# A change to a kernel

A Trainium2 kernel in raw Bass. Each change is traced through the code before it is run; then its result is given, and at the end why.

## The inputs

From the reference program:

~~~python
kernel_name = 'mk_gnn_resnorm_d4_gnn_r8_4d13f4'
~~~

The reference program's inputs, by name, type and shape:

~~~text
x: float32 [6250, 128]
src: int32 [100000]
dst: int32 [100000]
edge_attr_128: float32 [100000, 128]
edge_type_4: int32 [100000]
L0_gnn_W: float32 [4, 128, 128]
L0_gnn_att_vectors: float32 [5, 4, 64]
L0_gnn_confounder_probs: float32 [5]
L0_gnn_edge_importance: float32 [4]
L0_gnn_bias: float32 [128]
L1_gnn_Ws: float32 [3, 128, 128]
L1_gnn_Wd: float32 [3, 128, 128]
L1_gnn_att_s: float32 [3, 4, 32]
L1_gnn_att_d: float32 [3, 4, 32]
L1_gnn_b: float32 [3, 128]
L2_gnn_u: float32 [1, 64]
L2_gnn_w1a: float32 [256, 256]
L2_gnn_b1a: float32 [256]
L2_gnn_w1b: float32 [256, 256]
L2_gnn_b1b: float32 [256]
L2_gnn_w1c: float32 [256, 256]
L2_gnn_b1c: float32 [256]
L2_gnn_w2a: float32 [384, 256]
L2_gnn_b2a: float32 [256]
L2_gnn_w2b: float32 [256, 128]
L2_gnn_b2b: float32 [128]
L3_gnn_weight: float32 [128, 128]
~~~

## The kernel

This version passes the check below. Parts that the changes do not touch are left out, as marked.

~~~python
import concourse.bass as bass
from concourse import mybir
from contextlib import ExitStack
P = 128
N, E, D = 6250, 100000, 128
NT = -(-N // P)
NTP = NT + 1
NPAD = NTP * P
EC = -(-E // (28 * P)) * 28
EPAD = EC * P
H, C, K5, T4 = 4, 32, 5, 4
S = 4
B = 4
U = 2 * B
WIN = 32
IPC = WIN // S
# ... lines 17 to 23 stand in the diff
CL = 60
# ... lines 25 to 27 left out
REC = 20
# ... lines 29 to 33 left out
HID = 256
W2 = 2 * A0
OWN = D + T4 * H * K5
def gnn(nc, xT, src, dst, windows, edge_windows, W0, W0T, attI, attJ, probs, importance, bias0,
        Ws, WsT, Wd, WdT, attS, attD, bias1, w1a, b1a, w1b, b1b, w1c, b1c, w2a, b2a, w2b, b2b,
        w3T, out):
    fp32, bf16, i32, u32, u16 = (mybir.dt.float32, mybir.dt.bfloat16, mybir.dt.int32, mybir.dt.uint32,
                                     mybir.dt.uint16)
    ALU, ACT, AX = mybir.AluOpType, mybir.ActivationFunctionType, mybir.AxisListType
    ds = bass.ds
    V, A, PE, G = nc.vector, nc.scalar, nc.tensor, nc.gpsimd
# ... lines 45 to 51 left out
    tab1_d = [dram(f"table_layer1_{i}", [NPAD, A1], fp32) for i in range(3)]
# ... lines 53 to 56 left out
    with top:
        def sb(name, shape, dt=fp32, ctx=top):
            return ctx.enter_context(nc.sbuf_tensor(name, shape, dt))
        def pb(name, shape, dt=fp32, ctx=top):
            return ctx.enter_context(nc.psum_tensor(name, shape, dt))
        live = []
        def sem(name):
            live.append(nc.alloc_semaphore(name=name))
            return live[-1]
# ... lines 66 to 69 left out
        def bc(ap, axis, n):
            v = ap.unsqueeze(axis)
            shape = list(v.shape)
            shape[axis] = n
            return v.to_broadcast(shape)
        def flat(ap):
            return ap.rearrange("p a c -> p (a c)")
        xr = sb("xr", [P, NTP, D])
        ident = sb("ident", [P, P])
        identb = sb("identb", [P, P], bf16)
        nid = sb("nid", [P, NTP], i32)
# ... lines 81 to 86 stand in the diff
        strict = sb("strict", [P, P])
# ... lines 88 to 92 left out
        bias = sb("bias", [P, 4, D])
        with ExitStack() as ph:
# ... lines 95 to 105 left out
            CB = QG * IPC
            pool1 = sb("pool1", [P, 2 * 2 * CB * REC + 2 * 2 * (CB + IPC) * REC + 2 * QG * 2 * WIN], fp32, ph)
            pool2 = sb("pool2", [P, NTP * OWN], fp32, ph)
            behind, at = carve(pool1, 0, [CL, NT])
            of_cls, at = carve(pool1, at, [CL, NT])
            up_to, at = carve(pool1, at, [CL, NT])
            val, at1 = carve(pool1, at, [NT, 3, NT])
# ... lines 113 to 120 stand in the diff
                for half in range(2):
                    c, at = carve(pool1, at, [CB, REC], i32)
                    cbuf[v].append(c)
            fbuf = []
            for v in range(2):
                fbuf.append([])
                for half in range(2):
                    c, at = carve(pool1, at, [CB + IPC, REC], i32)
                    fbuf[v].append(c)
            we = []
# ... lines 131 to 147 stand in the diff
            oneH = [sb(f"oneH{i}", [P, NT, STEP], bf16, ph) for i in range(2)]
            ones = sb("ones", [P, P], fp32, ph)
            zerob = sb("zerob", [P, P], bf16, ph)
            upto = sb("upto", [P, P], fp32, ph)
            nrev = sb("nrev", [P, NT], fp32, ph)
# ... lines 153 to 158 left out
            strictb = sb("strictb", [P, P], bf16, ph)
# ... lines 160 to 167 stand in the diff
            dmax = sb("dmax", [NT, 1], fp32, ph)
            cnti = sb("cnti", [NT, 2], i32, ph)
# ... lines 170 to 190 left out
            totals = sb("totals", [1, 2], fp32, ph)
            tripi = sb("tripi", [1, 2], i32, ph)
# ... lines 193 to 199 left out
            aJ = sb("aJ", [P, H * K5], fp32, ph)
# ... lines 201 to 207 stand in the diff
                stage.append(c)
                c, at = carve(flat(xr[:, :, :]), at, [OWN])
                stageN.append(c)
            histp = pb("histp", [P, 512], fp32, ph)
            misc = pb("misc", [P, 512], fp32, ph)
            cnt = [pb(f"cnt{w}", [P, 512], fp32, ph) for w in range(2)]
# ... lines 214 to 220 stand in the diff
            wp = sem("score_weights_done")
            w_ok = sem("score_weights_copied")
# ... lines 223 to 230 left out
            hist_done = sem("hist_done")
# ... lines 232 to 250 left out
            rec_out = sem("records_stored")
# ... lines 252 to 258 stand in the diff
            blank = sem("buffers_blank")
            ex = sem("probs_exp_ready")
            own0_out = sem("own_parts_stored")
            xr_ok = sem("own_rows_copied")
            NCONST = 20
            r0 = flat(rhs0[:, :, :])
            block = ph.enter_context(nc.Block())
            def rounds_of(eng):
# ... lines 267 to 275 stand in the diff
                                (bias[:, 1:4, :], bias1.partition_broadcast(P)),
# ... lines 277 to 291 stand in the diff
                        to = sp.value_load(base_q[v][0:1, 0:1], min_val=0, max_val=GMAX - CB)
# ... lines 293 to 298 stand in the diff
                for half, d in enumerate((rec_d, rec0_d)):
                    sp.dma_start(d[:, ds(end, PADI), :], padr[half][:, :, :]).then_inc(rec_out, 16)
                sp.wait_ge(xr_ok, 1)
                sp.dma_start(own0_d, xown[:, :, D:OWN]).then_inc(own0_out, 16)
# ... lines 303 to 308 left out
            def _(pool):
# ... lines 310 to 360 left out
                for j in range(NT):
                    G.indirect_dma_start(out=xown[:, j, :], out_offset=None, in_=node0_d,
                                         in_offset=bass.IndirectOffsetOnAxis(
# ... lines 364 to 390 stand in the diff
                dve.wait_ge(hist_done, 1)
                V.tensor_copy(degIn[:, :], histp[:, 0:NT])
                dve.drain()
                V.tensor_scalar(rsn[:, :], degIn[:, :], float(CL - 1), -1.0, ALU.min, ALU.mult).then_inc(degs, 1)
# ... lines 395 to 437 left out
                last.then_inc(ranks, 1)
                dve.wait_ge(ordered, 1)
                V.tensor_copy(infos[:, :, :], misc[:, 0:2 * NT].rearrange("p (w j) -> p w j", w=2)).then_inc(info_ok, 1)
                V.tensor_copy(nid[:, 0:NT], misc[:, 2 * NT:3 * NT])
# ... lines 442 to 447 stand in the diff
# ... lines 448 to 464 left out
# ... lines 465 to 471 stand in the diff
                V.tensor_scalar(late[:, 0:1], starts[:, 1:2], float(WIN), None, ALU.mult)
# ... lines 473 to 475 left out
                V.drain().then_inc(trips_ok, 1)
# ... lines 477 to 563 left out
                with dve.Fori(0, n) as i:
                    records(i, 0)
                    choose(i + 1, nxt, True)
# ... lines 567 to 573 stand in the diff
# ... lines 574 to 576 left out
# ... lines 577 to 600 stand in the diff
                    at = slice(j * P, (j + 1) * P)
                    for q, (bank, cols, op) in enumerate(((tabp[0], W2, r0[:, 0:W2]), (tabp[1], W2, r0[:, W2:2 * W2]),
                                                          (ownp, OWN, rhsN[:, :]))):
# ... lines 604 to 615 stand in the diff
                for c in counted:
# ... lines 617 to 623 left out
                for l in range(3):
# ... lines 625 to 636 stand in the diff
                PE.matmul(misc[:, NT:2 * NT], ones[:, :], degIn[:, :], start=True, stop=True).then_inc(prefix, 1)
                pe.wait_ge(cls_ok, 1)
                for q in range(CL // CLS):
                    if q:
                        pe.wait_ge(cls_use, q)
# ... lines 642 to 648 stand in the diff
                    last = PE.matmul(misc[:, 0:3 * NT], one_lo[:, j, :], val[:, j, :, :].rearrange("p w j -> p (w j)"),
                                     start=(j == 0), stop=(j == NT - 1))
                last.then_inc(ordered, 1)
# ... lines 652 to 657 left out
                PE.matmul(misc[:, 2:4], ones[0:NT, :], cntf[:, :], start=True, stop=True).then_inc(ends_ps, 1)
                def select(i):
                    pe.wait_ge(sel_ok, i + 1)
                    for w in range(5):
                        last = PE.matmul(misc[:, w * 2 * QG:(w + 1) * 2 * QG], sel_l[:, w, :], oneq[:, :],
# ... lines 663 to 682 stand in the diff
                v = wps[:, 0:160].rearrange("p (t w) -> p t w", t=T4)
                A.activation(rhs0[:, :, D:A0], v[:, :, 0:20], ACT.Copy)
# ... lines 685 to 691 stand in the diff
                                                          (tabp[1], W2, stage[j % STG][:, W2:2 * W2]),
# ... lines 693 to 701 stand in the diff
                        for q in range(QG):
                            r = act.value_load(place_q[v][0:1, q:q + 1], min_val=0, max_val=CB)
                            for half in range(2):
                                last = A.activation(
                                    fbuf[v][half][:, ds(r, IPC), :].rearrange("p u w -> p (u w)").bitcast(u16),
                                    cbuf[v][half][:, q * IPC:(q + 1) * IPC, :].rearrange("p u w -> p (u w)").bitcast(u16),
# ... lines 708 to 713 stand in the diff
            return eng.value_load(trips[0:1, 0:1], min_val=1, max_val=GMAX // U - 3)
        fresh_semaphores()
        h = sb("h", [P, NTP, D])
        def node_table(tag, frm, rhs, pieces, stage, table, source=None):
            with ExitStack() as ph:
# ... lines 719 to 776 left out
                def _(pool):
# ... lines 778 to 782 left out
                    for j in range(NTP):
                        pool.wait_ge(staged, j + 2)
                        G.indirect_dma_start(out=table, out_offset=bass.IndirectOffsetOnAxis(
# ... lines 786 to 792 stand in the diff
            with ExitStack() as ph:
# ... lines 794 to 809 left out
# ... lines 810 to 816 stand in the diff
# ... lines 817 to 823 left out
                summed = sem(f"products_summed_{tag}")
                carried = sem(f"sum_before_shrunk_{tag}")
                z_ok = sem(f"exponential_sums_ready_{tag}")
# ... lines 827 to 832 stand in the diff
                @block.sync
                def _(sp):
                    def fetch(i, b):
# ... lines 836 to 847 left out
                        for u in range(B):
# ... lines 849 to 854 stand in the diff
                            sp.dma_start(sum_d[s][0:NPAD, :].rearrange("(r p) c -> p r c", p=P),
                                         bc(blank, 1, NTP)).then_inc(zeroed, 16)
# ... lines 857 to 865 left out
                def _(pool):
                    def gather(i, b):
                        pool.wait_ge(rec_in[b], (i + 1) * 16 * NREC)
                        for u in range(B):
                            pool.wait_ge(prods, (i * 2 + b) * B + u + 1)
                            pool.sem_inc(gate_p, 1)
                            for s in range(S):
                                at = (idx[b][:, u, s:s + 1] if T > 1 else
                                      rec[b][:, u, R_SRC + s:R_SRC + s + 1]).bitcast(u32)
# ... lines 875 to 880 stand in the diff
# ... lines 881 to 884 left out
                def _(act):
# ... lines 886 to 901 left out
                    with act.Fori(0, n) as i:
                        for b in range(2):
# ... lines 904 to 911 left out
                            for u in range(B):
                                act.wait_ge(carried, k * B + u + 1)
                                act.wait_ge(kept, k * B + u + 2 * B)
                                keep(js[u], run_z[b][:, :, u], sums[b][u - 1] if u else sums[1 - b][B - 1])
                    j = act.value_load(tile[1][0:1, B:B + 1], min_val=0, max_val=NT)
                    act.wait_ge(summed, n * U + 4)
                    act.wait_ge(kept, n * U + 2 * B)
# ... lines 919 to 937 stand in the diff
# ... lines 938 to 1013 left out
                    def weights(k, b):
# ... lines 1015 to 1024 left out
                        V.tensor_tensor_scan(run_z[b][:, :, :].rearrange("p l u -> p (l u)"),
                                             shrink[b][:, 0, :, :].rearrange("p l u -> p (l u)"),
                                             item_z[:, :, :].rearrange("p l u -> p (l u)"), 0.0, ALU.mult, ALU.add
# ... lines 1028 to 1033 stand in the diff
                    n = turns(dve)
# ... lines 1035 to 1040 left out
                    dve.drain()
# ... lines 1042 to 1050 stand in the diff
                            weights(k, b)
# ... lines 1052 to 1059 left out
                            weigh(k, b, 3)
# ... lines 1061 to 1066 stand in the diff
            def vector(dve):
# ... lines 1068 to 1087 left out
        with ExitStack() as att:
            SUMS0 = NTP * T4 * H * (C + 1)
            ROOM0 = NTP * T4 * A0
            big = sb("big", [P, max(ROOM0, SUMS0 + U * S * A0)], fp32, att)
# ... lines 1092 to 1102 left out
            def scratch(T):
                hf = flat(h[:, :, :])
                n = S * T * D
                prod = [hf[:, v * n:(v + 1) * n].rearrange("p (s w) -> p s w", s=S) for v in range(2)]
                zt = hf[:, 2 * n:2 * n + B * S * T4 * H * K5].rearrange(
                    "p (u s w) -> p u s w", u=B, s=S) if T > 1 else None
                return prod, zt
# ... lines 1110 to 1140 left out
                def _(act):
                    ln_s(act)
# ... lines 1143 to 1146 left out
            for b in range(2):
                v, at = room(at, B, S, A1)
# ... lines 1149 to 1164 stand in the diff
                        V.tensor_scalar(s1, a[:, :, :, C], 1e-16, None, ALU.add)
# ... lines 1166 to 1176 left out
                        else:
# ... lines 1178 to 1183 stand in the diff
                            ln_s(act)
# ... lines 1185 to 1200 left out
                def _(sp):
                    for to, frm in ((w1[:, :, :], w1a), (w2[:, :, :], w1b), (w3[:, :, :], w1c), (w4[:, :, :], w2a),
                                    (w5[:, :, :], w2b), (ba[:, :], b1a), (bb[:, :], b1b),
                                    (bcr[:, :], b1c.partition_broadcast(P)), (b4[:, :], b2a.partition_broadcast(P)),
                                    (b5[:, :], b2b.partition_broadcast(P))):
                        sp.dma_start(to, frm).then_inc(wm_in, 16)
                    sp.wait_ge(wm_in, 160)
# ... lines 1208 to 1361 left out
                    def join(i, u):
                        g = i * U + u
                        for f in range(2):
                            dve.wait_ge(lin1, g * 2 + f + 1)
                            V.tensor_tensor(h0[f][:, :], h0[f][:, :], ps1[f][:, :], ALU.add).then_inc(both1, 1)
                        dve.wait_ge(rec_in[u], (i + 1) * 16)
                        dve.wait_ge(lin2, g * 2 + 2)
                        V.tensor_copy(off[u % 2][:, :], rec[u][:, R_ANY:R_ANY + S].bitcast(fp32)).then_inc(masks, 1)
# ... lines 1370 to 1401 left out
                has = sb("has", [P, NTP], fp32, ph)
# ... lines 1403 to 1517 left out
                def _(dve):
                    V.tensor_tensor(xr[:, :, :], xr[:, :, :], bc(b5[:, :], 1, NTP), ALU.add)
                    dve.drain()
                    ln_v(dve)
                @block.scalar
                def _(act):
                    ln_s(act)
        fresh_semaphores()
        with ExitStack() as ph:
# ... lines 1527 to 1537 left out
            blank = sb("blank", [P, D], fp32, ph)
# ... lines 1539 to 1561 left out
                def _(sp):
                    sp.dma_start(w3[:, :], w3T).then_inc(w_in, 16)
                    sp.wait_ge(w_in, 16)
# ... lines 1565 to 1576 left out
                def _(dve):
                    V.memset(blank[:, :], 0.0).then_inc(blank_ok, 1)
                    V.tensor_scalar(iso[:, :], degO[:, :], 1.0, None, ALU.max).then_inc(deg_ok, 1)
                    V.tensor_scalar(spare[:, :], place[:, :], float(NT * P), None, ALU.add)
                    dve.wait_ge(root, 1)
                    V.reciprocal(iso[:, :], iso[:, :])
                    dve.drain()
                    V.tensor_tensor(h[:, :, :], xr[:, :, :], bc(iso[:, :], 2, D), ALU.mult)
                @block.scalar
                def _(act):
                    act.wait_ge(deg_ok, 1)
                    A.activation(iso[:, :], iso[:, :], ACT.Sqrt).then_inc(root, 1)
            with nc.Block() as block:
                @block.sync
                def _(sp):
                    n = turns(sp)
                    with sp.Fori(0, n) as i:
                        for u in range(U):
                            sp.wait_ge(used, i * U + u + 1)
                            sp.dma_start(rec[u][:, :], rec_d[:, ds(i * U + u, 1), :]
                                         .rearrange("p a w -> p (a w)")).then_inc(rec_in[u], 16)
# ... lines 1598 to 1618 left out
                def _(act):
                    act.sem_inc(msg_ok, 2)
                    n = turns(act)
                    with act.Fori(0, n) as i:
                        for u in range(U):
                            g, v = i * U + u, u % 2
                            act.wait_ge(msg_ps, g + 3)
                            act.wait_ge(passed, g * S + 2 * S)
                            A.activation(flat(msg[u][:, :, :]), psM[v][:, :], ACT.Copy).then_inc(msg_ok, 1)
# ... lines 1628 to 1677 left out
            with ExitStack() as fi:
                q = [sb(f"q{s}", [P, NT, D], fp32, fi) for s in range(2)]
                xn = sb("xn", [P, NT, D], fp32, fi)
                ison = sb("ison", [P, NT], fp32, fi)
# ... lines 1682 to 1714 left out
                    def _(act):
                        A.activation(ison[:, :], degOn[:, :], ACT.Sqrt).then_inc(mroot, 1)
# ... lines 1717 to 1758 left out
                    def _(dve):
                        dve.sem_inc(relud, 1)
                        def body(i, vs):
                            for v in vs:
                                dve.wait_ge(mult, i * 2 + v + 2)
                                x_ = flat(xn[:, ds(i * 2 + v, 1), :])
                                V.scalar_tensor_tensor(x_, pm[v][:, 0:D], 0.0, x_, ALU.max, ALU.add).then_inc(relud, 1)
                        per_tile(dve, body)
                ln_v, ln_s = normalised(xn[:, :, :], sq, mean[:, :], var[:, :], "L3")
                with nc.Block() as block:
                    @block.vector
                    def _(dve):
                        ln_v(dve)
                        V.drain().then_inc(out_ok, 1)
                    @block.scalar
                    def _(act):
                        ln_s(act)
                    @block.sync
                    def _(sp):
                        sp.wait_ge(out_ok, 1)
                        full = N // P
                        sp.dma_start(out[0:full * P, :].rearrange("(j p) c -> p j c", p=P),
                                     xn[:, 0:full, :]).then_inc(out_out, 16)
                        sp.dma_start(out[full * P:N, :], xn[0:N - full * P, full, :]).then_inc(out_out, 16)
                        sp.wait_ge(out_out, 32)
def lay_out(inputs):
    import numpy as np
    g = {k: np.asarray(v) for k, v in inputs.items()}
# ... lines 1787 to 1794 stand in the diff
    arrays["edge_windows"] = np.stack([a[k:k + E + 1] for k in range(S)], axis=1).reshape(E + 1, S * D)
    W0 = g["L0_gnn_W"]
# ... lines 1797 to 1799 left out
    for name, part in (("attI", att[:, :, :C]), ("attJ", att[:, :, C:])):
# ... lines 1801 to 1803 left out
        arrays[name] = a.reshape(D, H * K5)
# ... lines 1805 to 1808 left out
        arrays[name] = g["L1_gnn_" + name].transpose(1, 0, 2)
        arrays[name + "T"] = g["L1_gnn_" + name].transpose(2, 0, 1)
    for name, part in (("attS", g["L1_gnn_att_s"]), ("attD", g["L1_gnn_att_d"])):
# ... lines 1812 to 1814 left out
        arrays[name] = a.reshape(D, 3, H)
# ... lines 1816 to 1827 left out
    arrays = {f"in_{k}": np.ascontiguousarray(v) for k, v in arrays.items()}
# ... lines 1829 to 1834 left out
    arrays, _ = lay_out(inputs)
# ... lines 1836 to 1841 left out
~~~

## The check

Each version is built for the chip and then run in the instruction-level simulator with its race detector on. The run must end, and the outputs must be finite and agree with the reference within bounds. A version can fail by a data race, a semaphore race, a deadlock, NaN or inf, wrong values, a read of memory that it has not written, or a refusal by the build. The simulator fills memory that was never written with NaN and refuses most reads of bytes that still belong to an earlier tile.

## Change 1, to the kernel above

~~~diff
--- before.py
+++ after.py
@@ -17,7 +17,10 @@
 QG = 13
 STEP = 14
 STEPS = EC // (2 * STEP)
-EARLY, MIDDLE = 0, 20
+EARLY, MIDDLE = 12, 28
+HSTEP = 16
+HTURNS = 25
+EC2 = HTURNS * 2 * HSTEP
 STG = 4
 PADI = 2 * U + U
 RMAX = 160
@@ -81,6 +84,9 @@
         degI = sb("degI", [P, NTP])
         degO = sb("degO", [P, NTP])
         degOn = sb("degOn", [P, NT])
+        alone = sb("alone", [P, NT])
+        rlo = sb("rlo", [P, NT], bf16)
+        rhi = sb("rhi", [P, NT], bf16)
         trips = sb("trips", [1, 1], i32)
         iotaT = sb("iotaT", [P, T4])
         place = sb("place", [P, 1])
@@ -113,8 +119,6 @@
             one_lo, at = carve(pool1, 0, [NT, P])
             one_hi, at = carve(pool1, at, [NT, NT])
             assert at <= 3 * CL * NT
-            one_lo2, at = carve(pool1, 0, [NT, P])
-            one_hi2, at = carve(pool1, at, [NT, NT])
             cbuf, at = [], 0
             for v in range(2):
                 cbuf.append([])
@@ -131,17 +135,15 @@
             for v in range(2):
                 c, at = carve(pool1, at, [QG, 2 * WIN], i32)
                 we.append(c)
-            e32, part, at = [], [], 0
-            for w in range(2):
-                c, at = carve(pool2, at, [EC], i32)
-                e32.append(c)
+            part = []
+            e32, at = carve(pool2, 0, [EC], i32)
             for q in range(2):
                 c, at = carve(pool2, at, [EC], i32)
                 part.append(c)
             xTs, at = carve(pool2, at, [NT * P])
             xown, _ = carve(pool2, 0, [NTP, OWN])
-            lo = [sb(f"lo_{w}", [P, EC], bf16, ph) for w in "ds"]
-            hi = [sb(f"hi_{w}", [P, EC], bf16, ph) for w in "ds"]
+            lo = sb("lo_d", [P, EC], bf16, ph)
+            hi = sb("hi_d", [P, EC], bf16, ph)
             wide = sb("wide", [P, P, STEP], bf16, ph)
             row128 = sb("row128", [P, P], bf16, ph)
             oneL = [sb(f"oneL{i}", [P, P, STEP], bf16, ph) for i in range(2)]
@@ -160,8 +162,6 @@
             rank = sb("rank", [P, NT], fp32, ph)
             ranki = sb("ranki", [P, NT], i32, ph)
             rparts = sb("rparts", [P, 2, NT], i32, ph)
-            rlo = sb("rlo", [P, NT], bf16, ph)
-            rhi = sb("rhi", [P, NT], bf16, ph)
             tot = sb("tot", [P, NT], fp32, ph)
             incl = sb("incl", [P, NT], fp32, ph)
             infos = sb("infos", [P, 2, NT], fp32, ph)
@@ -201,7 +201,6 @@
             aS = sb("aS", [P, 3, H], fp32, ph)
             aD = sb("aD", [P, 3, H], fp32, ph)
             rhsN = sb("rhsN", [P, OWN], fp32, ph)
-            b0 = sb("b0", [1, D], fp32, ph)
             stage, stageN, at = [], [], 0
             for v in range(STG):
                 c, at = carve(flat(xr[:, :, :]), at, [T4 * A0])
@@ -214,7 +213,7 @@
             tabp = [pb(f"tabp{q}", [P, 512], fp32, ph) for q in range(2)]
             ownp = pb("ownp", [P, 512], fp32, ph)
             wps = pb("wps", [P, 512], fp32, ph)
-            edges_in = [sem("edges_in_d"), sem("edges_in_s")]
+            edges_in = sem("edges_in_d")
             cst2 = sem("consts_first")
             w_in = sem("weights_in")
             x_in = sem("features_in")
@@ -252,7 +251,6 @@
             trips_ok = sem("trip_counts_ready")
             pads_ok = sem("pad_records_ready")
             rows_in = sem("rows_in")
-            degO_ps = sem("out_degrees_ordered")
             gate_p, gate_s, gate_a = sem("pool_gate_records"), sem("sync_gate_records"), sem("act_gate_records")
             gate_v = sem("vector_gate_records")
             mx = sem("probs_max_ready")
@@ -267,9 +265,9 @@
                 return eng.value_load(rounds[0:1, 0:1], min_val=1, max_val=RMAX)
             @block.sync
             def _(sp):
-                sp.dma_start(e32[0][:, :], dst).then_inc(edges_in[0], 16)
+                sp.dma_start(e32[:, :], dst).then_inc(edges_in, 16)
                 for to, frm in ((wT[:, :, :], W0T), (aI[:, :], attI), (aJ[:, :], attJ),
-                                (rhs0[:, :, 0:D], W0), (b0[:, :], bias0.partition_broadcast(1)),
+                                (rhs0[:, :, 0:D], W0), (bias[:, 0, :], bias0.partition_broadcast(P)),
                                 (wsT[:, :, :], WsT), (wdT[:, :, :], WdT),
                                 (aS[:, :, :], attS), (aD[:, :, :], attD), (rhs1[:, :, 0:D], Ws),
                                 (impt[:, :], importance.partition_broadcast(P)),
@@ -277,15 +275,12 @@
                                 (soft[:, :], probs.partition_broadcast(P))):
                     sp.dma_start(to, frm).then_inc(w_in, 16)
                 sp.dma_start(xTs[:, :], xT).then_inc(x_in, 16)
-                sp.dma_start(e32[1][:, :], src).then_inc(edges_in[1], 16)
-                for j in range(NT):
+                sp.sem_inc(rec_out, 64)
+                def store_table(j):
                     sp.wait_ge(tab_sb, 3 * j + 3)
                     sp.dma_start(tab0_d[j * P:(j + 1) * P, :], stage[j % STG][:, :]).then_inc(tab_out[j % STG], 16)
                     sp.dma_start(node0_d[j * P:(j + 1) * P, :], stageN[j % STG][:, :]).then_inc(tab_out[j % STG], 16)
-                sp.wait_ge(trips_ok, 1)
-                sp.sem_inc(rec_out, 64)
-                n = rounds_of(sp)
-                with sp.Fori(0, n) as i:
+                def store_records(i):
                     for v in range(2):
                         sp.wait_ge(packed[v], i + 2)
                         sp.sem_inc(gate_s, 1)
@@ -293,6 +288,15 @@
                         sp.wait_ge(rec_out, (i * 2 + v) * 32 + 64)
                         for half, d in enumerate((rec_d, rec0_d)):
                             sp.dma_start(d[:, ds(to, CB), :], fbuf[v][half][:, 0:CB, :]).then_inc(rec_out, 16)
+                for j in range(MIDDLE):
+                    store_table(j)
+                store_records(0)
+                for j in range(MIDDLE, NT):
+                    store_table(j)
+                sp.wait_ge(trips_ok, 1)
+                n = rounds_of(sp)
+                with sp.Fori(1, n) as i:
+                    store_records(i)
                 end = sp.value_load(tripi[0:1, 0:1], min_val=0, max_val=GMAX - PADI)
                 sp.wait_ge(pads_ok, 2)
                 sp.wait_ge(rec_out, n * 64 + 64)
@@ -364,27 +368,22 @@
                                              ap=nid[:, j:j + 1].bitcast(u32), axis=0)).then_inc(rows_in, 16)
             @block.vector
             def _(dve):
-                def split(w):
-                    dve.wait_ge(edges_in[w], 16)
-                    V.tensor_scalar(part[0][:, :], e32[w][:, :], P - 1, None, ALU.bitwise_and)
-                    V.tensor_scalar(part[1][:, :], e32[w][:, :], 7, None, ALU.arith_shift_right)
-                    dve.drain()
-                    V.tensor_copy(lo[w][:, :], part[0][:, :])
-                    V.tensor_copy(hi[w][:, :], part[1][:, :])
-                    dve.drain()
-                def one_hots(w, first, last):
-                    with dve.Fori(first, last) as i:
-                        for v in range(2):
-                            dve.wait_ge(counted[v], i + w * STEPS + 1)
-                            at = (i * 2 + v) * STEP
-                            V.tensor_tensor(oneL[v][:, :, :], bc(lo[w][:, ds(at, STEP)], 1, P),
-                                            wide[:, :, :], ALU.is_equal)
-                            V.tensor_tensor(oneH[v][:, :, :], bc(hi[w][:, ds(at, STEP)], 1, NT),
-                                            wide[:, 0:NT, :], ALU.is_equal).then_inc(onehot[v], 1)
-                split(0)
+                dve.wait_ge(edges_in, 16)
+                V.tensor_scalar(part[0][:, :], e32[:, :], P - 1, None, ALU.bitwise_and)
+                V.tensor_scalar(part[1][:, :], e32[:, :], 7, None, ALU.arith_shift_right)
+                dve.drain()
+                V.tensor_copy(lo[:, :], part[0][:, :])
+                V.tensor_copy(hi[:, :], part[1][:, :])
+                dve.drain()
                 dve.wait_ge(cst2, NCONST)
-                one_hots(0, 0, STEPS)
-                split(1)
+                with dve.Fori(0, STEPS) as i:
+                    for v in range(2):
+                        dve.wait_ge(counted[v], i + 1)
+                        at = (i * 2 + v) * STEP
+                        V.tensor_tensor(oneL[v][:, :, :], bc(lo[:, ds(at, STEP)], 1, P),
+                                        wide[:, :, :], ALU.is_equal)
+                        V.tensor_tensor(oneH[v][:, :, :], bc(hi[:, ds(at, STEP)], 1, NT),
+                                        wide[:, 0:NT, :], ALU.is_equal).then_inc(onehot[v], 1)
                 V.tensor_copy(identb[:, :], ident[:, :])
                 V.tensor_copy(strictb[:, :], strict[:, :])
                 V.tensor_copy(onesb[:, :], ones[:, :])
@@ -442,6 +441,7 @@
                 V.tensor_copy(degI[:, 0:NT], misc[:, NT:2 * NT])
                 V.memset(degI[:, NT:NTP], 0.0)
                 V.memset(degO[:, NT:NTP], 0.0)
+                V.tensor_scalar(alone[:, :], nrev[:, :], float(8191 - N) + 0.5, None, ALU.is_lt)
                 V.tensor_scalar(nid[:, NT:NTP], place[:, :], float(NT * P), None, ALU.add)
                 dve.wait_ge(turned, 1)
                 V.tensor_reduce(dmax[:, :], cnt[1][0:NT, P:2 * P], AX.X, ALU.max)
@@ -465,7 +465,7 @@
                 V.tensor_tensor(starts[:, :], ends[:, :], cntf[:, :], ALU.subtract)
                 V.tensor_scalar(rgrid[:, :], rgrid[:, :], totals[:, 1:2], None, ALU.is_lt)
                 V.tensor_copy(tripi[:, 0:1], totals[:, 0:1])
-                V.tensor_scalar(tripi[:, 1:2], totals[:, 0:1], float(U - 1), None, ALU.add)
+                V.tensor_scalar(tripi[:, 1:2], totals[:, 0:1], float(U - 1), float(U * (HTURNS + 1)), ALU.add, ALU.max)
                 dve.drain()
                 V.tensor_reduce(roundf[:, :], rgrid[:, :], AX.X, ALU.add)
                 V.tensor_scalar(trips[:, :], tripi[:, 1:2], U.bit_length() - 1, None, ALU.arith_shift_right)
@@ -567,7 +567,6 @@
                     records(i, 1)
                     V.tensor_copy(chunk[:, :, :], nxt[:, :, :])
                     dve.drain()
-                one_hots(1, 0, STEPS)
                 V.tensor_reduce(tot[:, 0:1], soft[:, :], AX.X, ALU.max)
                 dve.drain()
                 V.tensor_scalar(soft[:, :], soft[:, :], tot[:, 0:1], None, ALU.subtract).then_inc(mx, 1)
@@ -577,24 +576,12 @@
                 V.reciprocal(tot[:, 2:3], tot[:, 1:2])
                 dve.drain()
                 V.tensor_scalar(soft[:, :], soft[:, :], tot[:, 2:3], None, ALU.mult)
-                dve.wait_ge(hist_done, 2)
-                dve.wait_ge(rec_out, n * 64 + 64)
                 V.memset(xown[:, NT:NTP, :], 0.0)
-                V.tensor_copy(degOn[:, :], histp[:, 0:NT])
-                dve.drain()
-                V.tensor_tensor(one_hi2[:, :, :], bc(rhi[:, :], 2, NT), bc(row128[:, 0:NT], 1, NT), ALU.is_equal)
-                V.tensor_tensor(one_lo2[:, :, :], bc(rlo[:, :], 2, P), bc(row128[:, :], 1, NT), ALU.is_equal)
-                dve.drain()
-                V.tensor_tensor(one_hi2[:, :, :], one_hi2[:, :, :], bc(degOn[:, :], 2, NT), ALU.mult).then_inc(ranks, 1)
-                V.tensor_scalar(incl[:, :], nrev[:, :], float(8191 - N) + 0.5, None, ALU.is_lt)
-                dve.drain()
-                V.tensor_tensor(degOn[:, :], degOn[:, :], incl[:, :], ALU.max)
+                dve.drain()
                 dve.wait_ge(rows_in, 16 * NT)
                 for v in range(STG):
                     dve.wait_ge(tab_out[v], 32 * uses(v))
-                V.tensor_copy(xr[:, :, :], xown[:, :, 0:D]).then_inc(xr_ok, 1)
-                dve.wait_ge(ordered, 2)
-                V.tensor_copy(degO[:, 0:NT], cnt[0][:, 0:NT])
+                V.tensor_tensor(xr[:, :, :], xown[:, :, 0:D], bc(bias[:, 0, :], 1, NTP), ALU.add).then_inc(xr_ok, 1)
             @block.tensor
             def _(pe):
                 def table_tile(j):
@@ -604,12 +591,9 @@
                         if j:
                             pe.wait_ge(tab_sb, (j - 1) * 3 + q + 1)
                         last = PE.matmul(bank[:, 0:cols], xTs[:, at], op, start=True, stop=True)
-                        if q == 2:
-                            last = PE.matmul(bank[:, 0:D], ones[0:1, :], b0[:, :], start=False, stop=True,
-                                             skip_group_check=True)
                         last.then_inc(tab_ps, 1)
-                def count(w, i, v):
-                    pe.wait_ge(onehot[v], i + 1 + w * STEPS)
+                def count(i, v):
+                    pe.wait_ge(onehot[v], i + 1)
                     for t in range(STEP):
                         last = PE.matmul(histp[:, 0:NT], oneL[v][:, :, t], oneH[v][:, :, t], start=False, stop=False)
                     last.then_inc(counted[v], 1)
@@ -625,12 +609,9 @@
                     PE.matmul(wps[:, 160 + 8 * l:164 + 8 * l], wsT[:, l, :], aS[:, l, :], start=True, stop=True)
                     last = PE.matmul(wps[:, 164 + 8 * l:168 + 8 * l], wdT[:, l, :], aD[:, l, :], start=True, stop=True)
                 last.then_inc(wp, 1)
-                pe.wait_ge(w_ok, 1)
-                pe.wait_ge(rhsn_ok, 1)
-                pe.wait_ge(x_in, 16)
-                for i in range(STEPS):
+                with pe.Fori(0, STEPS) as i:
                     for v in range(2):
-                        count(0, i, v)
+                        count(i, v)
                 PE.matmul(histp[:, 0:NT], zerob[:, :], zerob[:, 0:NT], start=False, stop=True).then_inc(hist_done, 1)
                 pe.wait_ge(degs, 1)
                 PE.matmul(misc[:, 0:NT], strict[:, :], degIn[:, :], start=True, stop=True)
@@ -642,7 +623,10 @@
                     c = flat(in_cls[:, q * CLS:(q + 1) * CLS, :])
                     PE.matmul(cnt[0][:, 0:CLS * NT], strictb[:, :], c, start=True, stop=True)
                     PE.matmul(cnt[1][:, 0:CLS * NT], onesb[:, :], c, start=True, stop=True).then_inc(cls_cnt, 1)
-                for j in range(EARLY, MIDDLE):
+                pe.wait_ge(w_ok, 1)
+                pe.wait_ge(rhsn_ok, 1)
+                pe.wait_ge(x_in, 16)
+                for j in range(EARLY):
                     table_tile(j)
                 pe.wait_ge(ranks, 1)
                 for j in range(NT):
@@ -663,20 +647,14 @@
                                          start=True, stop=True)
                     last.then_inc(sel_ps, 1)
                 select(0)
+                for j in range(EARLY, MIDDLE):
+                    table_tile(j)
+                select(1)
                 for j in range(MIDDLE, NT):
                     table_tile(j)
                 n = rounds_of(pe)
-                with pe.Fori(0, n) as i:
+                with pe.Fori(1, n) as i:
                     select(i + 1)
-                PE.matmul(histp[:, 0:NT], zerob[:, :], zerob[:, 0:NT], start=True, stop=False)
-                with pe.Fori(0, STEPS) as i:
-                    for v in range(2):
-                        count(1, i, v)
-                PE.matmul(histp[:, 0:NT], zerob[:, :], zerob[:, 0:NT], start=False, stop=True).then_inc(hist_done, 1)
-                pe.wait_ge(ranks, 2)
-                for j in range(NT):
-                    last = PE.matmul(cnt[0][:, 0:NT], one_lo2[:, j, :], one_hi2[:, j, :], start=(j == 0), stop=(j == NT - 1))
-                last.then_inc(ordered, 1)
             @block.scalar
             def _(act):
                 act.wait_ge(wp, 1)
@@ -685,7 +663,7 @@
                 A.activation(rhsN[:, D:OWN].rearrange("p (t w) -> p t w", t=T4), v[:, :, 20:40], ACT.Copy)
                 A.activation(rhs1[:, :, D:D + 2 * H], wps[:, 160:184].rearrange("p (l w) -> p l w", l=3), ACT.Copy
                              ).then_inc(w_ok, 1)
-                for j in range(NT):
+                def stage_tile(j):
                     if j >= STG:
                         act.wait_ge(tab_out[j % STG], j // STG * 32)
                     for q, (bank, cols, to) in enumerate(((tabp[0], W2, stage[j % STG][:, 0:W2]),
@@ -693,9 +671,7 @@
                                                           (ownp, OWN, stageN[j % STG][:, :]))):
                         act.wait_ge(tab_ps, j * 3 + q + 1)
                         A.activation(to, bank[:, 0:cols], ACT.Copy).then_inc(tab_sb, 1)
-                act.wait_ge(trips_ok, 1)
-                n = rounds_of(act)
-                with act.Fori(0, n) as i:
+                def pack(i):
                     for v in range(2):
                         act.wait_ge(rec_ok[v], i + 1)
                         act.sem_inc(gate_a, 1)
@@ -708,6 +684,15 @@
                                     ACT.Copy)
                             last = A.drain()
                         last.then_inc(packed[v], 1)
+                for j in range(MIDDLE):
+                    stage_tile(j)
+                pack(0)
+                for j in range(MIDDLE, NT):
+                    stage_tile(j)
+                act.wait_ge(trips_ok, 1)
+                n = rounds_of(act)
+                with act.Fori(1, n) as i:
+                    pack(i)
                 act.wait_ge(mx, 1)
                 A.activation(soft[:, :], soft[:, :], ACT.Exp).then_inc(ex, 1)
         def turns(eng):
@@ -786,7 +771,7 @@
                             ap=nid[:, j:j + 1].bitcast(u32), axis=0), in_=stage[:, j, :], in_offset=None
                         ).then_inc(rows_out, 16)
                     pool.wait_ge(rows_out, 16 * NTP)
-        def attention(tag, T, table, own, acc, g, prod, zt, blank=None):
+        def attention(tag, T, table, own, acc, g, prod, zt, blank=None, count=None):
             L = T * H
             ZW = H * K5 if T > 1 else H
             OW = T * ZW
@@ -810,7 +795,9 @@
                 PROD = (0, 1, 2, 1)
                 prod = [*prod, sb(f"prod_{tag}", [P, S, T * D], fp32, ph)]
                 carry = [sb(f"carry_{tag}{u}", [P, T * D], fp32, ph) for u in range(2)]
-                sums = [[pb(f"sums_{tag}{b}{u}", [P, 512], fp32, ph) for u in range(B)] for b in range(2)]
+                NB = 2 * B if T > 1 else B
+                banks = [pb(f"sums_{tag}{v}", [P, 512], fp32, ph) for v in range(NB)]
+                sums = [[banks[(b * B + u) % NB] for u in range(B)] for b in range(2)]
                 rec_in = [sem(f"rec_in_{tag}{b}") for b in range(2)]
                 own_in = [sem(f"own_in_{tag}{b}") for b in range(2)]
                 rec_read = [sem(f"rec_read_by_vector_{tag}{b}") for b in range(2)]
@@ -827,6 +814,13 @@
                 tiles_read = sem(f"tiles_read_{tag}")
                 kept = sem(f"sums_kept_{tag}")
                 blank_ok, zeroed = sem(f"zeros_ready_{tag}"), sem(f"sums_zeroed_{tag}")
+                if count is not None:
+                    ids, halves, lo, hi, wide, oneL, oneH, none = count
+                    ids_in, wide_ok = sem("sources_in"), sem("wide_ready")
+                    onehot = [sem(f"source_one_hot{b}") for b in range(2)]
+                    counted = [sem(f"source_counted{b}") for b in range(2)]
+                    hist_ok = sem("sources_counted")
+                    histp = pb(f"histp_{tag}", [P, 512], fp32, ph)
                 NREC = 3 if T > 1 else 1
                 ahead = T > 1
                 block = ph.enter_context(nc.Block())
@@ -849,6 +843,8 @@
                             j = sp.value_load(rec[b][0:1, u, R_J:R_J + 1], min_val=0, max_val=NT)
                             sp.dma_start(ob[b][:, u, :], own[:, ds(j, 1), :].rearrange("p a w -> p (a w)")
                                          ).then_inc(own_in[b], 16)
+                    if count is not None:
+                        sp.dma_start(ids, src).then_inc(ids_in, 16)
                     if blank is not None:
                         sp.wait_ge(blank_ok, 1)
                         for s in range(S):
@@ -875,6 +871,9 @@
                                 G.indirect_dma_start(out=g[b][:, u, s, :], out_offset=None, in_=table,
                                                      in_offset=bass.IndirectOffsetOnAxis(ap=at, axis=0)
                                                      ).then_inc(gathered[b], 16)
+                    if count is not None:
+                        G.iota(wide, [[1, P], [0, HSTEP]], base=0, channel_multiplier=0,
+                               allow_small_or_imprecise_dtypes=True).then_inc(wide_ok, 1)
                     n = turns(pool)
                     with pool.Fori(0, n) as i:
                         for b in range(2):
@@ -919,19 +918,38 @@
                     keep(j, run_z[1][:, :, B], sums[1][B - 1])
                 @block.tensor
                 def _(pe):
-                    pe.sem_inc(summed, 4)
-                    n = turns(pe)
-                    with pe.Fori(0, n) as i:
+                    def turn(i, counting):
                         for b in range(2):
                             for u in range(B):
                                 pe.wait_ge(prods, (i * 2 + b) * B + u + 1 + 2 * B)
-                                pe.wait_ge(kept, (i * 2 + b) * B + u + 2)
+                                pe.wait_ge(kept, (i * 2 + b) * B + u + 2 + 2 * B - NB)
+                                if counting and u == 0:
+                                    pe.wait_ge(onehot[b], i + 1)
+                                    for t in range(HSTEP):
+                                        last = PE.matmul(histp[:, 0:NT], oneL[b][:, :, t], oneH[b][:, :, t],
+                                                         start=False, stop=False)
+                                    last.then_inc(counted[b], 1)
                                 for s in range(S):
                                     PE.matmul(sums[b][u][:, 0:T * D], ident[:, :], prod[PROD[u]][:, s, :],
-                                              start=(s == 0), stop=False)
+                                              start=(s == 0), stop=False, skip_group_check=True)
                                 pe.wait_ge(carried, (i * 2 + b) * B + u + 1)
                                 PE.matmul(sums[b][u][:, 0:T * D], ident[:, :], carry[u % 2][:, :],
-                                          start=False, stop=True).then_inc(summed, 1)
+                                          start=False, stop=True, skip_group_check=True).then_inc(summed, 1)
+                    pe.sem_inc(summed, 4)
+                    n = turns(pe)
+                    if count is None:
+                        with pe.Fori(0, n) as i:
+                            turn(i, False)
+                    else:
+                        pe.wait_ge(wide_ok, 2)
+                        PE.matmul(histp[:, 0:NT], identb[:, :], none[:, 0:NT], start=True, stop=False)
+                        for b in range(2):
+                            pe.sem_inc(counted[b], 1)
+                        with pe.Fori(0, HTURNS) as i:
+                            turn(i, True)
+                        with pe.Fori(HTURNS, n) as i:
+                            turn(i, False)
+                        PE.matmul(histp[:, 0:NT], identb[:, :], none[:, 0:NT], start=False, stop=True).then_inc(hist_ok, 1)
                 @block.vector
                 def _(dve):
                     def scores(i, b):
@@ -1028,6 +1046,16 @@
                                              ).then_inc(z_ok, 1)
                     if blank is not None:
                         V.memset(blank, 0.0).then_inc(blank_ok, 1)
+                    if count is not None:
+                        V.memset(none, 0.0).then_inc(wide_ok, 1)
+                        dve.wait_ge(ids_in, 16)
+                        V.tensor_scalar(halves[0], ids, P - 1, None, ALU.bitwise_and)
+                        V.tensor_scalar(halves[1], ids, 7, None, ALU.arith_shift_right)
+                        dve.drain()
+                        V.tensor_copy(lo, halves[0])
+                        V.tensor_copy(hi, halves[1])
+                        dve.drain()
+                        dve.wait_ge(wide_ok, 2)
                     for c in rec_read:
                         dve.sem_inc(c, 1)
                     dve.sem_inc(prods, 2 * B)
@@ -1042,9 +1070,15 @@
                     if ahead:
                         scores(0, 0)
                         maxima(0, 0)
-                    with dve.Fori(0, n) as i:
+                    def turn(i, counting):
                         for b in range(2):
                             k = i * 2 + b
+                            if counting:
+                                dve.wait_ge(counted[b], i + 1)
+                                at = (i * 2 + b) * HSTEP
+                                V.tensor_tensor(oneL[b], bc(lo[:, ds(at, HSTEP)], 1, P), wide, ALU.is_equal)
+                                V.tensor_tensor(oneH[b], bc(hi[:, ds(at, HSTEP)], 1, NT), wide[:, 0:NT, :],
+                                                ALU.is_equal).then_inc(onehot[b], 1)
                             if not ahead:
                                 scores(i, b)
                                 maxima(k, b)
@@ -1061,6 +1095,16 @@
                             if ahead:
                                 maxima(k + 1, 1 - b)
                             carry_on(k, b, 3)
+                    if count is None:
+                        with dve.Fori(0, n) as i:
+                            turn(i, False)
+                    else:
+                        with dve.Fori(0, HTURNS) as i:
+                            turn(i, True)
+                        with dve.Fori(HTURNS, n) as i:
+                            turn(i, False)
+                        dve.wait_ge(hist_ok, 1)
+                        V.tensor_copy(degOn[:, :], histp[:, 0:NT])
         def normalised(v, t, mean, var, tag):
             half = sem(f"variance_{tag}")
             root = sem(f"root_{tag}")
@@ -1149,16 +1193,69 @@
                 g1.append(v)
             s1, at = room(at, NT, H)
             zeros, at = room(at, D)
+            def room_of(at, dt, *shape):
+                size = 1
+                for k in shape:
+                    size *= k
+                words = size if dt in (fp32, i32) else size // 2
+                names = "abcd"[:len(shape)]
+                return big[:, at:at + words].bitcast(dt).rearrange(
+                    f"p ({' '.join(names)}) -> p {' '.join(names)}", **dict(zip(names, shape))), at + words
+            spare1 = at
+            ids, at = room_of(at, i32, EC2)
+            halves = []
+            for w in range(2):
+                v, at = room_of(at, i32, EC2)
+                halves.append(v)
+            lo, at = room_of(at, bf16, EC2)
+            hi, at = room_of(at, bf16, EC2)
+            wide, at = room_of(at, bf16, P, HSTEP)
+            oneL, oneH = [], []
+            for b in range(2):
+                v, at = room_of(at, bf16, P, HSTEP)
+                oneL.append(v)
+                v, at = room_of(at, bf16, NT, HSTEP)
+                oneH.append(v)
+            none, at = room_of(at, bf16, P)
+            one_lo, at = room_of(spare1, fp32, NT, P)
+            one_hi, at = room_of(at, fp32, NT, NT)
+            row128, at = room_of(at, fp32, P)
+            count = (ids, halves, lo, hi, wide, oneL, oneH, none)
+            def order_degrees(ph):
+                degp = pb("degp", [P, 512], fp32, ph)
+                row_ok, one_ok, deg_ps = sem("row_ready"), sem("rank_one_hots_ready_d"), sem("out_degrees_ordered")
+                def pool_part(pool):
+                    G.iota(row128, [[1, P]], base=0, channel_multiplier=0,
+                           allow_small_or_imprecise_dtypes=True).then_inc(row_ok, 1)
+                def vector_part(dve):
+                    dve.wait_ge(row_ok, 1)
+                    V.tensor_tensor(one_hi, bc(rhi[:, :], 2, NT), bc(row128[:, 0:NT], 1, NT), ALU.is_equal)
+                    V.tensor_tensor(one_lo, bc(rlo[:, :], 2, P), bc(row128, 1, NT), ALU.is_equal)
+                    dve.drain()
+                    V.tensor_tensor(one_hi, one_hi, bc(degOn[:, :], 2, NT), ALU.mult)
+                    V.drain().then_inc(one_ok, 1)
+                    V.tensor_tensor(degOn[:, :], degOn[:, :], alone[:, :], ALU.max)
+                    dve.wait_ge(deg_ps, 1)
+                    V.tensor_copy(degO[:, 0:NT], degp[:, 0:NT])
+                def tensor_part(pe):
+                    pe.wait_ge(one_ok, 1)
+                    for j in range(NT):
+                        last = PE.matmul(degp[:, 0:NT], one_lo[:, j, :], one_hi[:, j, :], start=(j == 0), stop=(j == NT - 1))
+                    last.then_inc(deg_ps, 1)
+                return pool_part, vector_part, tensor_part
             for l in range(3):
                 node_table(f"L1{l}", h, rhs1,
                            [(0, 0, D + 2 * H, rhs1[:, l, :],
                              [(0, A1, lambda t: flat(stage1[:, ds(t, 1), :])),
                               (A1, A1 + H, lambda t: flat(own1[:, ds(t, 1), :]))])],
                            stage1, tab1_d[l])
-                attention(f"L1{l}", 1, tab1_d[l], own1, acc1, g1, *scratch(1), blank=zeros if l == 0 else None)
+                attention(f"L1{l}", 1, tab1_d[l], own1, acc1, g1, *scratch(1), blank=zeros if l == 0 else None,
+                          count=count if l == 0 else None)
                 if l == 2:
                     ln_v, ln_s = normalised(xr[:, :, :], h[:, :, :], mean[:, :], var[:, :], "L1")
-                with nc.Block() as block:
+                with ExitStack() as ph:
+                    block = ph.enter_context(nc.Block())
+                    parts = order_degrees(ph) if l == 0 else None
                     @block.vector
                     def _(dve):
                         a = acc1[:, 0:NT, :].rearrange("p j (l c) -> p j l c", c=C + 1)
@@ -1178,6 +1275,16 @@
                             V.tensor_tensor(xr[:, :, :], xr[:, :, :], h[:, :, :], ALU.add)
                             dve.drain()
                             ln_v(dve)
+                        if l == 0:
+                            dve.drain()
+                            parts[1](dve)
+                    if l == 0:
+                        @block.gpsimd
+                        def _(pool):
+                            parts[0](pool)
+                        @block.tensor
+                        def _(pe):
+                            parts[2](pe)
                     if l == 2:
                         @block.scalar
                         def _(act):
@@ -1787,8 +1894,8 @@
     def padded(a, rows, value=0):
         return np.concatenate([a, np.full((rows - a.shape[0],) + a.shape[1:], value, a.dtype)])
     arrays = {"xT": padded(g["x"], NT * P).T}
-    for name in ("src", "dst"):
-        arrays[name] = padded(g[name], EPAD, NT * P).reshape(P, EC)
+    for name, columns in (("src", EC2), ("dst", EC)):
+        arrays[name] = padded(g[name], columns * P, NT * P).reshape(P, columns)
     s, t = padded(g["src"], E + WIN + 1), padded(g["edge_type_4"], E + WIN + 1)
     arrays["windows"] = np.stack([a[k:k + E + 1] for a in (s, t) for k in range(WIN)], axis=1)
     a = padded(g["edge_attr_128"], E + S + 1)
~~~

### Trace

1. Hunks in order.
- Constants: EARLY/MIDDLE become 12/28. HSTEP 16, HTURNS 25 and EC2 = 800 are new.
- `alone`, `rlo`, `rhi` move to or join the top context.
- `one_lo2`/`one_hi2`, the second `e32`, `lo`, `hi`, and `b0` go. `edges_in` becomes one semaphore and `degO_ps` goes.
- SP: `bias[:, 0, :]` takes the place of `b0`. The table and record stores are interleaved.
- DVE: the source histogram and its ordering are removed, `tripi[1]` gets a floor, and the bias is added at the `xr` copy.
- PE: the bias matmul goes, counting becomes a Fori, and tables and selects are reordered.
- ACT: `stage_tile`/`pack` are interleaved.
- Attention: `count` parameter, `NB` banks, `kept` threshold, source histogram in turns, `histp_{tag}`.
- Layer 1: carves in `big`, `order_degrees` with bank `degp`.
- Host: `src` is padded to 800 columns.

2. Shapes. EC = ceil(100000/3584)*28 = 784, so STEPS = 28. EC2 = 25*2*16 = 800, and 102400 entries hold all 100000 edges. Padding is 6272, whose `hi` is 49. `wide[:, 0:NT, :]` reaches only 48, so padding adds to no count. In the last counted turn (i=24, b=1), `at` = 49*16 = 784 and the slice ends at 800, which is in bounds.

3. Does the interleaved first phase deadlock? PE runs tables 0..11, ranks, select(0), tables 12..27, select(1), tables 28..48, then select(2) onward. ACT stages 0..27, then pack(0), then 28..48. SP stores 0..27, records 0, then 28..48.
- Table 27 needs only ACT stages through 26 and slots freed by SP, all before either reaches round 0.
- `choose(1)` on DVE follows `records(0, 0)`, and select(1) answers it.
- `records(0, 1)` then lets pack(0) finish its v=1 half.
- Table 28 waits for `tab_sb` of tile 27, already made. Table 29 waits for stage 28, which follows pack(0).
- select(2) waits for tables, but pack(0) does not need it.
No cycle is visible. The bodies of `records` and `choose` are left out.

4. Are selects still complete? The old loop gave i+1 = 1..n. The new code gives select(1), then Fori(1, n) gives 2..n, the same set. Stores and packs are 0, then 1..n-1. For SP round 0, `rec_out` thresholds are 64 and 96. The initial 64 is now added early, and round 0, v=0 adds 32, so 96 is reachable. Some 3125 windows in rounds of 26 leave n far above 1.

5. Does moving the waits on `w_ok` and `rhsn_ok` after counting hide an operand? `table_tile` is their first consumer and still follows `w_ok`, `rhsn_ok` and `x_in`. The old PE waited for `rhsn_ok` before counting, while DVE's printed code before its one-hots never raises it. Its producer therefore cannot depend on counting.

6. Removed waits include `hist_done` 2, `ranks` 2, `ordered` 2 and DVE's `rec_out`. The last guarded `one_lo2` over the pool1 buffers, and both are gone. `xown[:, NT]` starts at word 49*208 = 10192. `xTs` now ends at 2352+6272 = 8624, so the memset overlaps none of the carved edge or feature data.

7. Bias. Rows 0..NT-1 previously received `b0` through PE. Now `xown[:, :, 0:D]` plus `bias[:, 0, :]` gives the same sum. The dummy tile NT becomes the bias instead of zero, which is finite padding. The DMA increments `w_in` in the position `b0` had, so the total is unchanged. `soft` is in the same list and is read by DVE before this. Whether other code writes `bias[:, 0, :]` is also not printed.

8. Trip floor. `max(total+7, 208) >> 3` is at least 26, so both Fori(0, 25) and Fori(25, n) have trips. Could an extra turn read unwritten records? Only a total of 200 or less raises n. The mean degree of 16 over 49 tiles, with rounding to groups of four per tile, puts totals near 215 or more. The floor then leaves n alone, so the 24 padding groups cover the same lookahead as before.

9. Four banks for T=1. Let g be the running index. The old wait was `kept` >= g+2 with eight banks, the new one is g+6 with four. ACT's own wait, g+8 before keep g, implies a start value of 8. So PE g needs keeps 0..g-3. Keep g-3 reads sum g-4, the former tenant of bank g%4, and it waits for `carried` g-2, so DVE's read is over too.
- g=3: needs `kept` 9, keep 0, which reads bank 3's initial content. Right.
- g=4: needs 10, keep 1, the reader of sum 0. Right.
- g=100: needs 106, keep 97, the reader of sum 96. Right.
The last keep reads `sums[1][B-1]`, bank 3, after `summed` n*U+4. For T=4, NB = 8 leaves both formula and banks as before.

10. Does the tighter wait close a cycle? Keep g-3 needs carry g-3, which needs sum g-4. Everything points to lower g. For T=1 `ahead` is false, so ACT's work for block k+1 need not precede keeps of block k in the printed order. Lines 904 to 911 are left out.

11. PSUM. Layer 1 uses four sums banks plus `histp`, five in all. `none` times `identb` with start=True clears the whole bank's bits in all four quadrants and sets columns 0..48. The sums' `first_mm` touch other banks, and the PSUM page of the Trainium skill limits the zero region to the output's bank. Interleaving therefore leaves the count intact. DVE reads only after `hist_ok`.

12. One-hots. `counted[b]` starts at 1. DVE turn 0 waits 1 and writes `oneL[0]`, and PE waits `onehot[0]` 1. Turn 1 waits 2, after PE's sixteen matmuls. Turn 24 waits 25, given by turn 23. `wide_ok` 2 requires both pool's iota and DVE's memset, so neither can stand in for the other. DMA `ids` has its own semaphore, and drains separate `halves`, `lo`, `hi` and their readers. Ids 0..127 are exact in bf16.

13. Space in `big`. It holds max(29600, 26400+4736) = 31136 words, with A0 = 148. Taking A1 = 132, spare1 is about 17748. Counting buffers add 7120, ending near 24868. The ordering buffers add 6272+2401+128, ending near 26549. Both fit and lie above `acc1`, `g1`, `s1` and `zeros`. Their overlap with each other is across Blocks.

14. `order_degrees`. `row_ok` covers the iota, a drain precedes the multiply, and `V.drain().then_inc(one_ok, 1)` covers both one-hots and the read of `degOn` before it is overwritten. PE writes `degp` with start at j=0, and DVE waits for `deg_ps`. `rlo`, `rhi` and `alone` persist in the top context. No printed read of `degO` or `degOn` precedes layer 1; the left-out lines are not judged.

15. Weighing. No fault was found. The riskiest new access is PE overwriting a shared sums bank while ACT or DVE still reads it, closed by `pe.wait_ge(kept, (i * 2 + b) * B + u + 2 + 2 * B - NB)`. Remaining risk lies in unseen lines: other users of `bias[:, 0, :]` and ACT's order. The forecast is a pass.

Verdict before the run: it passes the check (chance of passing: 77 in 100).

### Result

The version passed the check. It also gave the right result on a Trainium2 chip.

## Why change 1 passed

A near version produced NaN or inf:

~~~text
NonfiniteError: ison has 800000 nonfinite elements, 99.64923469387756%
~~~

From that version to this one:

~~~diff
--- before.py
+++ after.py
@@ -796,5 +796,7 @@
                 prod = [*prod, sb(f"prod_{tag}", [P, S, T * D], fp32, ph)]
                 carry = [sb(f"carry_{tag}{u}", [P, T * D], fp32, ph) for u in range(2)]
-                sums = [[pb(f"sums_{tag}{b}{u}", [P, 512], fp32, ph) for u in range(B)] for b in range(2)]
+                NB = 2 * B if T > 1 else B
+                banks = [pb(f"sums_{tag}{v}", [P, 512], fp32, ph) for v in range(NB)]
+                sums = [[banks[(b * B + u) % NB] for u in range(B)] for b in range(2)]
                 rec_in = [sem(f"rec_in_{tag}{b}") for b in range(2)]
                 own_in = [sem(f"own_in_{tag}{b}") for b in range(2)]
@@ -819,5 +821,5 @@
                     counted = [sem(f"source_counted{b}") for b in range(2)]
                     hist_ok = sem("sources_counted")
-                    HIST = slice(256, 256 + NT)
+                    histp = pb(f"histp_{tag}", [P, 512], fp32, ph)
                 NREC = 3 if T > 1 else 1
                 ahead = T > 1
@@ -921,10 +923,10 @@
                             for u in range(B):
                                 pe.wait_ge(prods, (i * 2 + b) * B + u + 1 + 2 * B)
-                                pe.wait_ge(kept, (i * 2 + b) * B + u + 2)
+                                pe.wait_ge(kept, (i * 2 + b) * B + u + 2 + 2 * B - NB)
                                 if counting and u == 0:
                                     pe.wait_ge(onehot[b], i + 1)
                                     for t in range(HSTEP):
-                                        last = PE.matmul(sums[b][0][:, HIST], oneL[b][:, :, t], oneH[b][:, :, t],
-                                                         start=False, stop=False, skip_group_check=True)
+                                        last = PE.matmul(histp[:, 0:NT], oneL[b][:, :, t], oneH[b][:, :, t],
+                                                         start=False, stop=False)
                                     last.then_inc(counted[b], 1)
                                 for s in range(S):
@@ -941,7 +943,6 @@
                     else:
                         pe.wait_ge(wide_ok, 2)
+                        PE.matmul(histp[:, 0:NT], identb[:, :], none[:, 0:NT], start=True, stop=False)
                         for b in range(2):
-                            PE.matmul(sums[b][0][:, HIST], identb[:, :], none[:, 0:NT],
-                                      start=True, stop=False, skip_group_check=True)
                             pe.sem_inc(counted[b], 1)
                         with pe.Fori(0, HTURNS) as i:
@@ -949,9 +950,5 @@
                         with pe.Fori(HTURNS, n) as i:
                             turn(i, False)
-                        pe.wait_ge(kept, n * U + 2 * B + 1)
-                        for b in range(2):
-                            last = PE.matmul(sums[b][0][:, HIST], identb[:, :], none[:, 0:NT],
-                                             start=False, stop=True, skip_group_check=True)
-                        last.then_inc(hist_ok, 1)
+                        PE.matmul(histp[:, 0:NT], identb[:, :], none[:, 0:NT], start=False, stop=True).then_inc(hist_ok, 1)
                 @block.vector
                 def _(dve):
@@ -1108,7 +1105,5 @@
                             turn(i, False)
                         dve.wait_ge(hist_ok, 1)
-                        V.tensor_copy(degOn[:, :], sums[0][0][:, HIST])
-                        dve.drain()
-                        V.tensor_tensor(degOn[:, :], degOn[:, :], sums[1][0][:, HIST], ALU.add)
+                        V.tensor_copy(degOn[:, :], histp[:, 0:NT])
         def normalised(v, t, mean, var, tag):
             half = sem(f"variance_{tag}")
~~~

The count could break most easily inside PSUM. In `turn`, every item issues `start=(s == 0)` between two batches of histogram matmuls. By the PSUM skill page, that start clears the has-written bits of the whole 2 KiB bank in the quadrants written, not only of its 128 columns. `histp = pb(f"histp_{tag}", [P, 512], fp32, ph)` gives the count its own bank. The four shared `banks` make room for it where eight filled PSUM, and the tighter `kept` wait keeps that sharing safe.

The near version counted in `sums[b][0][:, HIST]`. Each start of the sum in `sums[b][0]` cleared those bits, so the next count matmul overwrote the earlier partial. Its closing matmul with `none` and `start=False` then met clear bits and wrote zeros, so `degOn` became 0 plus 0.

`alone` likely marks only the 6272 - 6250 = 22 padding nodes. Every real node then keeps degree 0, and its inverse root is not finite. That fits the message: 6250 * 128 = 800000 of 6272 * 128 = 802816 elements, 99.649%. The printed `ison` is only `[P, NT]`, so the factor 128 likely comes from a view broadcast over D. The lines that invert it are left out. The overwrite rule comes from the skill page; the message shows only its effect.

The trace in hindsight. Step 11 decided it: a separate bank, opened once, which the sums' starts cannot clear. Step 9 closed the bank sharing, and its waits recount correctly.

Step 4 is false at "3125 windows in rounds of 26 leave n far above 1". 100000/32 = 3125 ignores the 128 partitions of each buffer. Spread over them it is about 24.4, below one round of 26, so that sum does not support its claim about n.

Step 8's "totals near 215 or more" was a guess. Step 13's start of 17748 took an unprinted A1. Steps 3, 7, 10 and 14 leaned on left-out lines. The pass settles these doubts for the test's inputs: unseen users of `bias[:, 0, :]`, ACT's order, the record total and the room in `big`.

To carry over. When a long accumulation is interleaved with other matmul groups, check that no other group's start falls in its bank and quadrants, even at disjoint columns. Where banks are shared to make room, recount the wait that frees each one.
